# A change to a kernel

A Trainium2 kernel in raw Bass. Each change is traced through the code before it is run; then its result is given, and at the end why.

## The inputs

From the reference program:

~~~python
kernel_name = 'mk_seq_preln_d1_jaxref_r8_9fd931'
~~~

The reference program's inputs, by name, type and shape:

~~~text
L0_attn_x: float32 [16, 256, 128]
L0_attn_W_kv: float32 [128, 32]
L0_attn_g_kv: float32 [32]
L0_attn_W_kdec: float32 [32, 128]
L0_attn_W_vdec: float32 [32, 128]
L0_attn_W_q: float32 [128, 64]
L0_attn_W_qdec: float32 [64, 128]
L0_attn_W_krope: float32 [128, 512]
L0_attn_W_qrope: float32 [64, 512]
L0_attn_W_o: float32 [128, 128]
L0_ffn_phi_w: float32 [2048, 128]
L0_ffn_phi_b: float32 [2048]
L0_ffn_expert_w: float32 [64, 128, 128]
L0_ffn_expert_b: float32 [64, 128]
~~~

## The kernel

This version passes the check below. Parts that the changes do not touch are left out, as marked.

~~~python
import concourse.bass as bass
from concourse import mybir
from contextlib import ExitStack
F32 = mybir.dt.float32
F32R = mybir.dt.float32r
BF16 = mybir.dt.bfloat16
F16 = mybir.dt.float16
ALU = mybir.AluOpType
ACT = mybir.ActivationFunctionType
AX = mybir.AxisListType
BATCH, T, D = 16, 256, 128
HEADS, HD, ROPE = 16, 8, 32
QR, KVR = 64, 32
# ... lines 14 to 18 left out
TILES = BATCH * T // 128
# ... lines 20 to 23 left out
PLACES = [{(0, 1): 0, (0, 0): 1, (1, 1): 2}, {(0, 0): 0, (1, 1): 1, (0, 1): 2}]
CHUNK = 512
STEPS = BATCH * T // CHUNK
NCH = NS // 128
def wait(eng, sem, value):
    if isinstance(value, int) and value <= 0:
        return
    eng.wait_ge(sem, value)
class Chain:
    def __init__(self, eng, sem):
        self.eng, self.sem, self.per, self.n, self.base = eng, sem, None, 0, 0
    def start(self, turn):
        if self.per is None and self.n:
            self.per = self.n
        self.base, self.n = (turn * self.per if self.per else 0), 0
    def link(self, ins, meanwhile=None):
# ... lines 40 to 43 left out
        self.eng.wait_ge(self.sem, self.base + self.n)
def settle(eng, passed):
    eng.sem_inc(passed, 1)
def layernorm(dve, passed, link, src, stats, moments, var, rstd, var_ready, rstd_ready, turn, dst,
              meanwhile=(None, None, None)):
    for i in range(2):
        ins = dve.bn_stats(stats[:, i, :], src[:, i, :])
    link(ins, meanwhile[0])
    settle(dve, passed)
    for i in range(2):
        ins = dve.bn_aggr(moments[:, i, :], stats[:, i, :])
    link(ins, meanwhile[1])
    dve.tensor_scalar(var[:, :], moments[:, :, 1], LN_EPS, None, ALU.add).then_inc(var_ready, 1)
    if meanwhile[2]:
        meanwhile[2]()
    wait(dve, rstd_ready, turn)
    for i in range(2):
        ins = dve.tensor_scalar(dst[:, i, :], src[:, i, :], moments[:, i, 0:1], rstd[:, i:i + 1],
                                ALU.subtract, ALU.mult)
    return ins
def layer_kernel(nc, x, w_qkv, w_k, w_q, w_kcv, w_qc, g_kv, w_o, phi_t, phi_b, exp_w, exp_b,
                 c_ident, c_rope, c_mask, c_ones, c_same, c_dshift, c_cshift, c_expert,
                 content_d, rope_d, max_d, out):
    with ExitStack() as stack:
# ... lines 68 to 70 left out
        xn2 = sb("xn2", [128, TILES, D])
        xT2h = sb("xT2h", [128, TILES * 128], F32R)
        xT2l = sb("xT2l", [128, TILES * 128], F32R)
        ident = sb("ident", [128, 128])
# ... lines 75 to 79 left out
        attention(nc, x, w_qkv, w_k, w_q, w_kcv, w_qc, g_kv, w_o, phi_t, phi_b, c_ident, c_rope,
                  c_mask, c_ones, c_dshift, content_d, rope_d, max_d, x2, xn2, xT2h, xT2l, ident,
# ... lines 82 to 87 left out
        dispatch(nc, phi_b, exp_w, exp_b, c_cshift, c_same, c_expert, xn2, xT2h, xT2l, ident,
                 high, low, bias, shift_raw, raw, mcT, yt, sbias, shift_c, same)
        combine(nc, x2, xT2h, xT2l, ident, high, low, mcT, yt, sbias, shift_c, same, out)
def attention(nc, x, w_qkv, w_k, w_q, w_kcv, w_qc, g_kv, w_o, phi_t, phi_b, c_ident, c_rope,
              c_mask, c_ones, c_dshift, content_d, rope_d, max_d, x2, xn2, xT2h, xT2l, ident,
              raw, high, low, rot, bias, shift_raw):
    with ExitStack() as stack:
# ... lines 95 to 98 left out
        def sem(name):
            return stack.enter_context(nc.semaphore(name))
# ... lines 101 to 107 left out
        wqkv = sb("wqkv", [128, QR + KVR])
        wo = sb("wo", [128, D])
        rope = sb("rope", [128, 2, T])
# ... lines 111 to 117 left out
        stats, stats2 = sb("stats", [128, 2, 6]), sb("stats2", [128, 2, 6])
        moments, moments2 = sb("moments", [128, 2, 2]), sb("moments2", [128, 2, 2])
        rstd, rstd2 = sb("rstd", [128, 2]), sb("rstd2", [128, 2])
        xn = sb("xn", [128, 2, D])
        lat = sb("lat", [128, 2, QR + KVR])
        sq, kvn = sb("sq", [128, 2, KVR]), sb("kvn", [128, 2, KVR])
        ssum, mkv, rkv = sb("ssum", [128, 2]), sb("mkv", [128, 2]), sb("rkv", [128, 2])
        var, var2 = sb("var", [128, 2]), sb("var2", [128, 2])
# ... lines 126 to 129 left out
        x2s, xn2s = sb("x2s", [128, 2, D]), sb("xn2s", [128, 2, D])
        vp = sb("vp", [128, 2, 2, HEADS * 32 + 32])
        xT, xT2 = sb("xT", [128, T]), sb("xT2", [128, T])
        xTh, xTl = sb("xTh", [128, T], F32R), sb("xTl", [128, T], F32R)
        lT = [sb(f"lT{i}", [128, 4, 128], F32R) for i in range(2)]
        prod = sb("prod", [128, 2, 4, 2, T])
        braw, brest = sb("braw", [128, NCH]), sb("brest", [128, NCH])
        bpart = sb("bpart", [128, 3, NCH], BF16)
        rh, rl = sb("rh", [128, 2, 4 * T], F16), sb("rl", [128, 2, 4 * T], F16)
        ch, cl = sb("ch", [128, 2 * T], F16), sb("cl", [128, 2 * T], F16)
        mT = sb("mT", [2 * HEADS, T], F16)
        qs = [sb(f"qs{i}", [128, HEADS, T], F16) for i in range(2)]
        ks = [sb(f"ks{i}", [128, HEADS, T], F16) for i in range(2)]
        pt = sb("pt", [128, 2, GROUPS, 384])
        rden, outT = sb("rden", [128, T]), sb("outT", [128, T])
# ... lines 145 to 147 left out
        misc = pb("misc", [128, 512])
# ... lines 149 to 154 left out
        lat_ps, lat_read, lst_ready = sem("lat_ps"), sem("lat_read"), sem("lst_ready")
# ... lines 156 to 163 left out
        st_done, exp_done, masked, pv_done = (sem("st_done"), sem("exp_done"), sem("masked"),
                                              sem("pv_done"))
# ... lines 166 to 172 stand in the diff
        c_set, c_ln1, c_lat = sem("chain_setup"), sem("chain_ln1"), sem("chain_latent")
        c_max, c_ln2, c_norm = sem("chain_max"), sem("chain_ln2"), sem("chain_norm")
        passed_dve, passed_pool = sem("passed_dve"), sem("passed_pool")
        phi_in, b_in, bpart_ready = sem("phi_in"), sem("b_in"), sem("bpart_ready")
        bias_zero, bias_in, shift_in = sem("bias_zero"), sem("bias_in"), sem("shift_in")
        high_ready, low_ready = sem("high_ready"), sem("low_ready")
# ... lines 179 to 194 stand in the diff
            @block.sync
            def _(sp):
                def x_of(b):
                    if isinstance(b, int):
                        return x[b].rearrange("(i p) d -> p i d", p=128)
                    return x[bass.ds(b, 1)].rearrange("a (i p) d -> p (a i) d", p=128)
                for dst, src in ((ident[:, :], c_ident), (wqkv[:, :], w_qkv)):
# ... lines 202 to 210 left out
                for i in range(4):
                    sp.dma_start(craw[32 * i:32 * i + 32, 1:3, :], w_kcv).then_inc(loaded, 16)
# ... lines 213 to 219 stand in the diff
                        sp.dma_start(xt[:, par], x_of(k + 2)).then_inc(x_in[par], 16)
                    if nxt:
# ... lines 222 to 250 left out
                    if isinstance(k, int) and k == BATCH - 1:
# ... lines 252 to 254 left out
                        sp.wait_ge(rope_lo, 2 * BATCH)
# ... lines 256 to 262 left out
                    if prev:
                        if not nxt:
                            wait(sp, x2_ready, k - 1)
# ... lines 266 to 268 left out
                    if nxt:
# ... lines 270 to 276 left out
                        rotary(qs[1 - par], 1, 0, (0, 32))
                        content(qs[1 - par], 0, (0, 0, 1))
# ... lines 279 to 285 stand in the diff
            def _(pool):
                fills = [(power[:, :], -0.5), (vp[:, 0], 0.0), (vp[:, 1], 0.0)]
# ... lines 288 to 294 stand in the diff
                        pool.wait_ge(rope_hi, 2 * BATCH)
                        pool.memset(bias, 0.0).then_inc(bias_zero, 1)
                    def inverse_root(src, ready, dst, done, turn):
                        wait(pool, ready, turn)
                        pool.tensor_tensor(dst[:, :], src[:, :], power[:, :],
                                           ALU.pow).then_inc(done, 1)
# ... lines 301 to 316 left out
                    if prev:
                        causal(0)
                    if ahead:
# ... lines 320 to 325 stand in the diff
                        causal(2)
                    if nxt:
# ... lines 328 to 330 left out
                        pool.tensor_tensor(rl[:, 1, :], rot[:, 1, :], rh[:, 1, :],
                                           ALU.subtract).then_inc(rope_lo, 1)
                    if prev:
# ... lines 334 to 342 stand in the diff
            def _(act):
                def prepare():
                    act.wait_ge(loaded, 16 * LOADS)
                    act.activation(wkh, raw[:, 0:1024], ACT.Copy).then_inc(cast, 1)
                    act.activation(wqh, raw[:, 1024:], ACT.Copy).then_inc(cast, 1)
                    act.activation(wqch[:, :], craw[:, 0, :], ACT.Copy).then_inc(cast, 1)
                    act.activation(ident16[:, :], ident[:, :], ACT.Copy).then_inc(cast, 1)
# ... lines 350 to 356 stand in the diff
                        wait(act, hi_out[side], 16 * turn)
                        act.activation(rh[:, side, :], rot[:, side, :],
                                       ACT.Copy).then_inc(rope_hi, 1)
                    def exps(u):
                        wait(act, st_done, 8 * (k - 1) + u + 1)
                        wait(act, pv_done, 4 * (k - 1) + u // 2 - 1)
                        b = 2 * (u % 2)
                        act.activation(pt[:, (u // 2) % 2, b:b + 2, :], score[:, 0:2, 0:384],
                                       ACT.Exp, scale=SCALE).then_inc(exp_done, 1)
                    if prev:
                        exps(0)
                        exps(1)
                    if nxt:
                        rotary_hi(1, k + 1)
                    if prev:
                        exps(2)
                    if ahead:
# ... lines 374 to 376 left out
                        act.activation(xT[:, :], misc[:, 0:T], ACT.Copy)
                        wait(act, proj_done, UNITS * (k + 1) + 4)
                        act.activation(xTh[:, :], misc[:, 0:T], ACT.Copy).then_inc(xT_ready, 1)
# ... lines 380 to 387 stand in the diff
                                       misc[:, :], ACT.Copy).then_inc(lT_ready, 1)
                    if cur:
                        wait(act, mT_ps, k + 1)
                        act.activation(mT[:, :], misc[0:32, 0:128].bitcast(F16),
                                       ACT.Copy).then_inc(mT_ready, 1)
                        wait(act, mT_ready, k + 1)
                        act.dma_start(max_d, mT[:, :]).then_inc(m_out, 16)
                    if nxt:
                        wait(act, v_ps, k + 2)
                        wait(act, pv_done, 4 * k)
                        for i in range(2):
                            for g in range(GROUPS):
                                at = 128 * g
                                ins = act.activation(
                                    vp[:, 1 - par, i, at:at + 160].rearrange(
                                        "p (m a) -> p m a", a=40)[:, :, 0:HD],
                                    misc[:, 128 * i + 32 * g:128 * i + 32 * g + 32]
                                    .rearrange("p (m d) -> p m d", m=PER), ACT.Copy)
                        ins.then_inc(v_ready, 1)
                    if cur:
# ... lines 408 to 410 left out
                    if ahead:
                        rotary_hi(0, k + 2)
# ... lines 413 to 419 stand in the diff
                        act.activation(ch[:, :], proj[:, (UNITS - 1) % 2, :],
                                       ACT.Copy).then_inc(content_hi, 1)
                    if isinstance(k, int) and k == BATCH - 1:
# ... lines 423 to 436 stand in the diff
                setup, bias_chain = Chain(dve, c_set), Chain(dve, c_bias)
                ln1, lats = Chain(dve, c_ln1), Chain(dve, c_lat)
                maxs, ln2, norm = Chain(dve, c_max), Chain(dve, c_ln2), Chain(dve, c_norm)
# ... lines 440 to 442 left out
                def prepare():
                    dve.wait_ge(loaded, 16 * LOADS)
                    setup.link(dve.tensor_scalar(cgain[:, :, :], craw[:, 1:3, :], gain[:, 0:1],
                                                 None, ALU.mult))
                    setup.link(dve.tensor_copy(cgain_hi[:, :, :], cgain[:, :, :]))
                    dve.tensor_copy(wkcv[0:64, :, :], cgain[0:64, :, :])
                    dve.tensor_tensor(wkcv[64:128, :, :], cgain[64:128, :, :],
                                      cgain_hi[64:128, :, :].bitcast(F32), ALU.subtract)
                    dve.wait_ge(cast, 7)
                    for lo, whole, hi in ((wkl, raw[:, 0:1024], wkh), (wql, raw[:, 1024:], wqh),
# ... lines 453 to 459 stand in the diff
                        h = unit_heads(u)
                        at = slice(h[0], h[1] + 1, h[1] - h[0])
                        dve.tensor_reduce(mx[:, 0, at], score[:, 2:4, 0:128], AX.X, ALU.max)
                        dve.tensor_reduce(mx[:, 1, at], score[:, 2:4, 128:384], AX.X,
                                          ALU.max).then_inc(max_read, 1)
                    def rotate(n):
                        side, c = n // 4, n % 4
                        wait(dve, proj_done, UNITS * (k + 2) + n + 1)
                        if c == 0:
                            wait(dve, rope_sum, 2 * k + side + 3)
                        dve.tensor_tensor(prod[:, side, c], proj[:, n % 2, :]
                                          .rearrange("p (a t) -> p a t", a=2), rope[:, :, :],
                                          ALU.mult).then_inc(proj_read, 1)
                    def low_parts():
                        if nxt:
                            wait(dve, rope_hi, 2 * k + 3)
                            wait(dve, lo_out[0], 16 * (k + 1))
                            dve.tensor_tensor(rl[:, 0, :], rot[:, 0, :], rh[:, 0, :],
                                              ALU.subtract).then_inc(rope_lo, 1)
                    def second_maxima():
                        if cur:
                            maxima(1)
                    if cur:
                        maxima(0)
                    if ahead:
                        ln1.start(k + 2)
                        wait(dve, x_in[par], 16 * (pair + 2))
                        wait(dve, xT_ps, k + 2)
                        wait(dve, xn_ready, k + 2)
                        layernorm(dve, passed_dve, ln1.link, xt[:, par], stats, moments, var, rstd,
# ... lines 490 to 494 left out
                    if cur:
                        maxima(2)
                    if ahead:
# ... lines 498 to 514 stand in the diff
                        dve.tensor_tensor(lst[:, :, QR:2 * QR], q, lst[:, :, 0:QR].bitcast(F32),
# ... lines 516 to 521 stand in the diff
                    if ahead:
                        wait(dve, rkv_ready, k + 3)
                        link(dve.tensor_tensor(kvn[:, :, :], kv, rkv[:, :].unsqueeze(2)
                                               .broadcast_to([128, 2, KVR]), ALU.mult))
                        parts = lst[:, :, 2 * QR:].rearrange("p i (r a c) -> p i r a c", r=2, a=2)
                        for r in range(2):
                            ins = dve.tensor_copy(parts[:, :, r, 0], kvn[:, :, :])
                        link(ins)
                        for r in range(2):
                            ins = dve.tensor_tensor(parts[:, :, r, 1], kvn[:, :, :],
                                                    parts[:, :, r, 0].bitcast(F32), ALU.subtract)
                        ins.then_inc(lst_ready, 1)
                        if isinstance(k, int) and k == -2:
                            prepare()
# ... lines 536 to 547 stand in the diff
                        for i in range(3):
                            dve.tensor_copy(bpart[:, i, :], rest[:, :]).then_inc(bpart_ready, 1)
                            if i < 2:
                                dve.wait_ge(bpart_ready, i + 1)
                                bias_chain.link(dve.tensor_tensor(brest[:, :], rest[:, :],
                                                                  bpart[:, i, :], ALU.subtract))
                                rest = brest
                    if ahead:
                        rotate(0)
                        rotate(1)
                        rotate(2)
                        rotate(3)
                    if prev:
                        norm.start(k - 1)
                        wait(dve, pv_done, 4 * k)
                        wait(dve, y_ps, k - 1)
                        norm.link(dve.reciprocal(rden[:, :], acc[:, T:2 * T]))
                        dve.tensor_tensor(outT[:, :], acc[:, 0:T], rden[:, :],
# ... lines 566 to 590 stand in the diff
                                          ALU.subtract).then_inc(proj_read, 1)
                    if isinstance(k, int) and k == BATCH - 1:
# ... lines 593 to 608 stand in the diff
                        bank = proj[:, n % 2, :]
                        xh, xl = xTh[:, :], xTl[:, :]
                        q = lT[par][:, 0:2, :].rearrange("p a t -> p (a t)")
                        kv = lT[par][:, 2:4, :].rearrange("p a t -> p (a t)")
                        for a in range(2):
# ... lines 614 to 616 left out
                            elif n < 8:
                                w = slice(256 * (n - 4) + 128 * a, 256 * (n - 4) + 128 * a + 128)
                                passes = ((wqh[:, w], q), (wql[:, w], q))
                            elif a == 0:
                                passes = ((wqch[:, :], q), (wqcl[:, :], q))
                            else:
                                passes = ((wkcv[:, 0, :], kv),)
                            for i, (w, m) in enumerate(passes):
                                ins = pe.matmul(bank[:, T * a:T * a + T], w, m, start=(i == 0),
                                                stop=(i == len(passes) - 1))
                        ins.then_inc(proj_done, 1)
                    def keys_by_queries(u):
                        wait(pe, exp_done, 8 * (k - 1) + u)
                        for e, h in enumerate(unit_heads(u)):
                            bank = score[:, e, :]
                            for i, j in ((0, 0), (0, 1), (1, 1)):
                                at = 128 * PLACES[e][i, j]
                                ins = pe.matmul(bank[:, at:at + 128],
# ... lines 635 to 638 left out
                    def queries_by_keys(u):
                        wait(pe, max_read, 8 * k + u)
                        for e, h in enumerate(unit_heads(u)):
# ... lines 642 to 645 left out
                            for i, j, at in ((0, 0, 0), (1, 1, 128), (1, 0, 256)):
                                ins = pe.matmul(bank[:, at:at + 128],
# ... lines 648 to 651 left out
                    def weigh(g, den):
                        wait(pe, masked, 8 * (k - 1) + 2 * g + 2)
                        for i, q in ((0, 0), (0, 1), (1, 1)):
                            for j in range(GROUPS):
# ... lines 656 to 658 left out
                                at = 128 * PLACES[j % 2][i, q]
                                to = T * den + 128 * q
                                ins = pe.matmul(
                                    acc[32 * j:32 * j + 32, to:to + 128], w,
                                    pt[:, g % 2, j, at:at + 128],
# ... lines 664 to 667 left out
                    if prev:
                        wait(pe, m_in, 16 * k)
                    for u in range(8):
                        if prev:
                            keys_by_queries(u)
                        if cur:
                            if u == 0:
                                wait(pe, stack_in[par], STACKED * (pair + 1))
                            queries_by_keys(u)
# ... lines 677 to 683 stand in the diff
                            ins.then_inc(xT_ps, 1)
                        if ahead and u == 3:
                            wait(pe, xT_ready, k + 3)
                            for i in range(2):
                                ins = pe.matmul(misc[:, 96 * i:96 * i + 96],
# ... lines 689 to 691 left out
                        if prev and u >= 2:
                            if u == 2:
# ... lines 694 to 702 stand in the diff
                                        misc[:, 256 * a + 128 * i:256 * a + 128 * i + 128],
                                        lst[:, i, 128 * a:128 * a + 128].bitcast(F32),
                                        ident[:, :])
# ... lines 706 to 712 left out
                    if ahead:
# ... lines 714 to 716 left out
                    if cur:
                        wait(pe, mp_ready, k + 1)
                        if ahead:
                            wait(pe, lT_ready, k + 3)
                        else:
                            wait(pe, xT2_read, k - 1)
                        for i in range(2):
                            ins = pe.transpose(misc[0:32, 64 * i:64 * i + 64].bitcast(F16),
# ... lines 725 to 727 left out
                    if ahead:
                        project(2)
                    if prev:
                        weigh(3, 0)
                    if ahead:
                        project(3)
                    if prev:
                        weigh(3, 1)
                    if nxt:
                        if cur:
                            wait(pe, mT_ready, k + 1)
                        elif ahead:
                            wait(pe, lT_ready, k + 3)
                        for i in range(2):
                            ins = pe.matmul(misc[:, 128 * i:128 * i + 128],
# ... lines 743 to 745 left out
                    if ahead:
                        wait(pe, lT_ready, k + 3)
                        project(4)
                    if prev:
                        wait(pe, out_ready, k)
                        if nxt:
                            wait(pe, v_ready, k + 2)
                        elif cur:
                            wait(pe, mT_ready, k + 1)
                        else:
                            wait(pe, xT2_read, k - 1)
                        for i in range(2):
                            ins = pe.matmul(misc[:, 128 * i:128 * i + 128],
                                            outT[:, 128 * i:128 * i + 128], wo[:, :],
                                            start=True, stop=True)
                        ins.then_inc(y_ps, 1)
# ... lines 762 to 774 stand in the diff
             phT_h, phT_l, bias, shift_raw, xs, mcT, yt, sbias, shift_c, same):
    with ExitStack() as stack:
# ... lines 777 to 780 left out
        def sem(name):
            return stack.enter_context(nc.semaphore(name))
# ... lines 783 to 828 left out
        def steps(eng, step):
# ... lines 830 to 832 left out
            for rnd in range(2):
# ... lines 834 to 836 left out
                with eng.Fori(first, TILES // 4) as quad:
# ... lines 838 to 841 left out
        with nc.Block() as block:
            @block.sync
            def _(sp):
                def step(rnd, quad, r, make, shifts, use):
                    t = 4 * quad + r
                    u = TILES * rnd + t
                    if isinstance(u, int) and u == 4:
                        sp.wait_ge(lg_done, 1)
                    wait(sp, summed, u - 4)
                    if make is not None:
                        at = bass.ds(128 * t, 128)
                        for dst, src in ((xth[r][:, :], xT2h[:, at]), (xtl[r][:, :], xT2l[:, at])):
                            sp.dma_start(dst.bitcast(F32), src.bitcast(F32)).then_inc(d_in[r], 16)
                    if shifts is not None:
                        at = bass.ds(t - 1 + TILES * (rnd - shifts), 1)
                        sp.dma_start(xd[(r - 1) % 4][:, :], xn2[:, at, :]
                                     .rearrange("p a d -> p (a d)")).then_inc(xd_in[(r - 1) % 4], 16)
                    if isinstance(u, int) and u == 3:
                        sp.dma_start(ew[:, :, :], exp_w.rearrange("n d h -> d n h")
                                     ).then_inc(ew_in, 16)
                        sp.dma_start(eb[:, :], exp_b).then_inc(ew_in, 16)
                        sp.dma_start(e_rows[:, :, :], c_expert).then_inc(ew_in, 16)
                        sp.dma_start(rawc[:, :], c_cshift).then_inc(c_in, 16)
                        sp.dma_start(same[:, :], c_same).then_inc(c_in, 16)
                        sp.dma_start(sbias[:, :], phi_b.rearrange("(c s) -> s c", s=128),
                                     allow_slow_non_contiguous=True).then_inc(c_in, 16)
                steps(sp, step)
            @block.gpsimd
            def _(pool):
# ... lines 871 to 876 left out
                def step(rnd, quad, r, make, shifts, use):
                    t = 4 * quad + r
                    u = TILES * rnd + t
                    if make == 1:
                        cmc.start(t)
                        wait(pool, mcm_ready, t + 1)
                        wait(pool, mc_ps, t)
                        wait(pool, mcp_ready, t)
                        link = cmc.link
                        settle(pool, passed)
                        link(pool.tensor_copy(mcp[:, 0, :], mcm[:, r % 2, :]))
                        link(pool.tensor_tensor(resc[:, :], mcm[:, r % 2, :], mcp[:, 0, :],
                                                ALU.subtract))
                        settle(pool, passed)
                        link(pool.tensor_copy(mcp[:, 1, :], resc[:, :]))
                        pool.tensor_tensor(mcp[:, 2, :], resc[:, :], mcp[:, 1, :],
                                           ALU.subtract).then_inc(mcp_ready, 1)
                    if shifts is not None:
                        wait(pool, den_ready, u)
                        w = e[:, (r - 1) % 4, :].rearrange("p (n s) -> p n s", s=SLOTS)
                        pool.tensor_tensor(w, w, rden[:, (r - 1) % 2, :].unsqueeze(2)
                                           .broadcast_to([128, HALF_E, SLOTS]),
                                           ALU.mult).then_inc(scaled, 1)
# ... lines 900 to 905 left out
            def _(act):
                act.activation(identb[:, :], ident[:, :], ACT.Copy).then_inc(cast, 1)
                act.activation(shift[:, :], shift_raw, ACT.Copy).then_inc(cast, 1)
                def step(rnd, quad, r, make, shifts, use):
                    t = 4 * quad + r
                    u = TILES * rnd + t
                    if shifts is not None:
                        b = (r - 1) % 2
                        wait(act, md_ps, u)
                        wait(act, shifted, u - 2)
                        act.activation(mdT[:, b, :], tp[0:96, 0, 0:128],
                                       ACT.Copy).then_inc(mdT_ready, 1)
                        wait(act, shifted, u)
                        wait(act, summed, u - 4)
                        act.activation(e[:, (r - 1) % 4, :], lg[:, b, :],
                                       ACT.Exp).then_inc(exp_done, 1)
                        if shifts == 1:
                            tile = t - 1 + TILES * (rnd - shifts)
                            wait(act, mc_ps, tile + 1)
                            act.activation(mcT[:, bass.ds(128 * tile, 128)],
                                           tp[0:96, 1, 0:64].bitcast(BF16),
                                           ACT.Copy).then_inc(mcT_ready, 1)
                steps(act, step)
                act.wait_ge(c_in, 48)
                act.activation(shift_c[:, :], rawc[:, :], ACT.Copy).then_inc(cast, 1)
# ... lines 931 to 939 left out
                def turned(g):
                    act.wait_ge(th_ps, g + 1)
                    wait(act, y_ps, g - 1)
                    act.activation(thT[:, g % 2].rearrange("p i t -> p (i t)"), tp[:, g % 2, :],
                                   ACT.Copy).then_inc(thT_ready, 1)
# ... lines 945 to 953 left out
            def _(dve):
                cmd = Chain(dve, c_md)
                cden, cex = Chain(dve, c_den), Chain(dve, c_ex)
                def moments(half):
# ... lines 958 to 960 left out
                    cex.link(ins)
                    for i in range(8):
                        ins = dve.bn_aggr(mo[:, i, :], st[:, i, :])
                    cex.link(ins)
# ... lines 965 to 969 left out
                def step(rnd, quad, r, make, shifts, use):
                    t = 4 * quad + r
                    u = TILES * rnd + t
                    if make is not None:
                        b = r % 2
                        by_slot = lg[:, b, :].rearrange("p (n s) -> p n s", s=SLOTS)
                        by_expert = lg[:, b, :].rearrange("p (n s) -> p s n", s=SLOTS)
                        cmd.start(u)
                        wait(dve, lg_done, u + 1)
                        wait(dve, md_ps, u)
                        wait(dve, md_ready, u)
                        cmd.link(dve.tensor_reduce(md[:, :], by_slot, AX.X, ALU.max))
                        cmd.link(dve.tensor_copy(mdp[:, 0, :], md[:, :]))
                        dve.tensor_tensor(mdp[:, 1, :], md[:, :], mdp[:, 0, :].bitcast(F32),
                                          ALU.subtract).then_inc(md_ready, 1)
                        mc_t = mc[:, bass.ds(t, 1), :].rearrange("p a s -> p (a s)")
                        if make == 1:
                            wait(dve, mcm_ready, t)
                        dve.tensor_reduce(mc_t if make == 0 else mc2[:, :], by_expert, AX.X,
                                          ALU.max).then_inc(mc_read, 1)
                    if shifts is not None:
                        cden.start(u - 1)
                        wait(dve, exp_done, u)
                        wait(dve, scaled, u - 2)
                        wait(dve, den_ready, u - 1)
                        cden.link(dve.tensor_reduce(
                            den[:, :], e[:, (r - 1) % 4, :].rearrange("p (n s) -> p n s", s=SLOTS),
                            AX.X, ALU.add))
                        dve.reciprocal(rden[:, (r - 1) % 2, :], den[:, :]).then_inc(den_ready, 1)
                    if make == 1:
                        wait(dve, mc_read, u + 1)
                        wait(dve, mcp_ready, t - 1)
                        dve.tensor_tensor(mcm[:, b, :], mc2[:, :], mc_t,
                                          ALU.max).then_inc(mcm_ready, 1)
                    if rnd == 2 and r == 1:
                        moments(0)
                    if isinstance(t, int) and t == 2 and rnd > 0:
                        dve.wait_ge(summed, TILES * (use + 1))
                        dve.tensor_scalar(xs[:, HALF * use:HALF * use + HALF], xacc[:, :],
                                          CLIP_LOW, CLIP_HIGH, ALU.max,
                                          ALU.min).then_inc(xs_ready, 1)
# ... lines 1011 to 1018 left out
            def _(pe):
                pe.wait_ge(cast, 1)
                pe.wait_ge(filled, 2)
                def slots(half):
                    pe.wait_ge(xs_ready, half + 1)
                    pe.wait_ge(exp_done, 2 * TILES - 1 + half)
                    for i in range(8):
                        c = 8 * half + i
                        ins = pe.transpose(lg[:, half, 128 * i:128 * i + 128],
                                           xs[:, 128 * c:128 * c + 128], ident[:, :])
                    ins.then_inc(x_ps, 1)
                def step(rnd, quad, r, make, shifts, use):
                    t = 4 * quad + r
                    u = TILES * rnd + t
                    if shifts is not None:
                        wait(pe, md_ready, u)
                        wait(pe, mdT_ready, u - 1)
                        pe.transpose(tp[0:96, 0, 0:128],
                                     mdp[:, :, :].bitcast(F32).rearrange("p a n -> p (a n)"),
                                     ident[:, :]).then_inc(md_ps, 1)
# ... lines 1039 to 1090 left out
                def turn(g):
                    pe.wait_ge(th_ready, g + 1)
                    wait(pe, thT_ready, g - 1)
                    for i in range(4):
                        ins = pe.transpose(tp[:, g % 2, 128 * i:128 * i + 128],
                                           th[:, 4 * g + i, :], ident[:, :])
                    ins.then_inc(th_ps, 1)
                def expert(g):
                    pe.wait_ge(thT_ready, g + 1)
                    wait(pe, y_ready, g - 1)
                    for i in range(4):
                        c = 4 * g + i
                        at = slice(512 * (g % 2) + 128 * i, 512 * (g % 2) + 128 * i + 128)
                        pe.matmul(xacc[:, at], e_rows[:, c, :], eb[:, :], start=True, stop=False,
# ... lines 1105 to 1122 left out
def combine(nc, x2, xT2h, xT2l, ident, phT_h, phT_l, mcT, yt, sbias, shift, same, out):
    with ExitStack() as stack:
# ... lines 1125 to 1128 left out
        def sem(name):
            return stack.enter_context(nc.semaphore(name))
# ... lines 1131 to 1156 left out
        with nc.Block() as block:
            @block.sync
            def _(sp):
                def step(pair, par, make, use, end):
                    q = 2 * pair + par
                    if end:
                        wait(sp, res_ready, q - 1)
                        sp.dma_start(out_v[:, bass.ds(4 * (q - 2), 4), :],
                                     res[:, par]).then_inc(stored[par], 16)
# ... lines 1166 to 1169 left out
            def _(act):
                def step(pair, par, make, use, end):
                    q = 2 * pair + par
                    if end:
                        wait(act, y_ps, q - 1)
                        wait(act, t_ps, q - 2)
                        act.activation(yT[:, :], yps[:, :], ACT.Copy).then_inc(yT_ready, 1)
                    if make:
                        wait(act, y_ps, q - 1)
                        for c in range(NCH):
                            wait(act, lg_done, NCH * q + c + 1)
                            act.activation(e[par][:, c, :], lg[:, c % 4, :], ACT.Exp,
                                           bias=sbias[:, c:c + 1]).then_inc(exp_done, 1)
                steps(act, step)
            @block.vector
            def _(dve):
                adds, recs = Chain(dve, c_add), Chain(dve, c_rec)
                def step(pair, par, make, use, end):
# ... lines 1188 to 1211 left out
                    for j in range(4):
# ... lines 1213 to 1217 left out
                        if j == 1 and end:
                            wait(dve, t_ps, q - 1)
                            wait(dve, stored[par], 16 * (pair - 1))
# ... lines 1221 to 1229 left out
            def _(pe):
                def step(pair, par, make, use, end):
                    q = 2 * pair + par
                    at = bass.ds(CHUNK * q, CHUNK)
# ... lines 1234 to 1328 left out
~~~

## The check

Each version is built for the chip and then run in the instruction-level simulator with its race detector on. The run must end, and the outputs must be finite and agree with the reference within bounds. A version can fail by a data race, a semaphore race, a deadlock, NaN or inf, wrong values, a read of memory that it has not written, or a refusal by the build. The simulator fills memory that was never written with NaN and refuses most reads of bytes that still belong to an earlier tile.

## Change 1, to the kernel above

~~~diff
--- before.py
+++ after.py
@@ -166,7 +166,7 @@
         out_ready, y_ps, x2_ready = sem("out_ready"), sem("y_ps"), sem("x2_ready")
         v_ps, v_ready = sem("v_ps"), sem("v_ready")
         xn2_ready, xT2_ps, xT2_read = sem("xn2_ready"), sem("xT2_ps"), sem("xT2_read")
-        xT2_done, kept = sem("xT2_done"), sem("kept")
+        xT2_done, x2_kept, xn2_kept = sem("xT2_done"), sem("x2_kept"), sem("xn2_kept")
         var_ready, rstd_ready = sem("var_ready"), sem("rstd_ready")
         var2_ready, rstd2_ready = sem("var2_ready"), sem("rstd2_ready")
         mkv_ready, rkv_ready = sem("mkv_ready"), sem("rkv_ready")
@@ -179,16 +179,15 @@
         first_loaded, c_bias = sem("first_loaded"), sem("chain_bias")
         LOADS = 17
         def steps(eng, step):
-            step(-1, 0, False, False, False, True)
-            step(-1, 1, False, False, True, True)
-            step(0, 0, False, True, True, True)
-            step(0, 1, True, True, True, True)
-            with eng.Fori(1, BATCH // 2 - 1) as pair:
-                step(pair, 0, True, True, True, True)
-                step(pair, 1, True, True, True, True)
-            step(BATCH // 2 - 1, 0, True, True, True, False)
-            step(BATCH // 2 - 1, 1, True, True, False, False)
-            step(BATCH // 2, 0, True, False, False, False)
+            def flags(k):
+                return [0 <= k + lead < BATCH for lead in range(-2, 3)]
+            for k in range(-2, 4):
+                step(k // 2, k % 2, *flags(k))
+            with eng.Fori(2, BATCH // 2 - 1) as pair:
+                for par in range(2):
+                    step(pair, par, True, True, True, True, True)
+            for k in range(BATCH - 2, BATCH + 2):
+                step(k // 2, k % 2, *flags(k))
         def unit_heads(u):
             return [PER * (2 * (u % 2) + e) + u // 2 for e in range(2)]
         with nc.Block() as block:
@@ -213,7 +212,7 @@
                 for i in range(3):
                     sp.dma_start(gain[32 * i:32 * i + 32, :], g_kv).then_inc(loaded, 16)
                 sp.dma_start(gain[96:128, :], g_kv).then_inc(loaded, 16)
-                def step(pair, par, prev, cur, nxt, ahead):
+                def step(pair, par, late, prev, cur, nxt, ahead):
                     k = 2 * pair + par
                     if ahead and not (isinstance(k, int) and k == -2):
                         wait(sp, xn_ready, k + 1)
@@ -279,7 +278,8 @@
                         wait(sp, lo_out[1], 16 * (k + 2))
                         rotary(qs[1 - par], 1, 1, (64,))
                 steps(sp, step)
-                sp.wait_ge(kept, 2 * BATCH)
+                sp.wait_ge(x2_kept, BATCH)
+                sp.wait_ge(xn2_kept, BATCH)
                 sp.wait_ge(bias_in, 48)
                 sp.wait_ge(shift_in, 16)
             @block.gpsimd
@@ -288,7 +288,7 @@
                 for n, (place, value) in enumerate(fills):
                     pool.memset(place, value).then_inc(zeroed, 1)
                     pool.wait_ge(zeroed, n + 1)
-                def step(pair, par, prev, cur, nxt, ahead):
+                def step(pair, par, late, prev, cur, nxt, ahead):
                     k = 2 * pair + par
                     if isinstance(k, int) and k == BATCH - 1:
                         pool.wait_ge(rope_lo, 2 * BATCH)
@@ -320,6 +320,8 @@
                         inverse_root(var, var_ready, rstd, rstd_ready, k + 3)
                     if prev:
                         causal(1)
+                    if late:
+                        inverse_root(var2, var2_ready, rstd2, rstd2_ready, k - 1)
                     if ahead:
                         inverse_root(mkv, mkv_ready, rkv, rkv_ready, k + 3)
                     if prev:
@@ -334,9 +336,6 @@
                         causal(3)
                     if ahead:
                         add(0)
-                    if prev:
-                        inverse_root(var2, var2_ready, rstd2, rstd2_ready, k)
-                    if ahead:
                         add(1)
                 steps(pool, step)
             @block.scalar
@@ -350,7 +349,7 @@
                     act.activation(identb[:, :], ident[:, :], ACT.Copy).then_inc(cast, 1)
                     for i in range(2):
                         act.activation(mask[:, i, :], maskf[:, :], ACT.Copy).then_inc(cast, 1)
-                def step(pair, par, prev, cur, nxt, ahead):
+                def step(pair, par, late, prev, cur, nxt, ahead):
                     k = 2 * pair + par
                     def rotary_hi(side, turn):
                         wait(act, rope_sum, 2 * turn + side + 1)
@@ -380,8 +379,19 @@
                         if isinstance(k, int) and k == -2:
                             prepare()
                     if prev:
-                        for u in range(3, 8):
+                        for u in range(3, 6):
                             exps(u)
+                    if late:
+                        wait(act, xT2_ps, k - 1)
+                        wait(act, xT2_done, k - 2)
+                        act.activation(xT2[:, :], misc[:, 0:T], ACT.Copy)
+                        act.activation(xT2h[:, bass.ds(T * (k - 2), T)], misc[:, 0:T],
+                                       ACT.Copy).then_inc(xT2_read, 1)
+                        act.activation(xn2[:, bass.ds(2 * (k - 2), 2), :], xn2s[:, :, :],
+                                       ACT.Copy).then_inc(xn2_kept, 1)
+                    if prev:
+                        exps(6)
+                        exps(7)
                     if ahead:
                         wait(act, lT_ps, k + 3)
                         act.activation(lT[par][:, :, :].rearrange("p a t -> p (a t)"),
@@ -413,7 +423,7 @@
                     if prev:
                         wait(act, x2_ready, k)
                         act.activation(x2[:, bass.ds(2 * (k - 1), 2), :], x2s[:, :, :],
-                                       ACT.Copy).then_inc(kept, 1)
+                                       ACT.Copy).then_inc(x2_kept, 1)
                     if ahead:
                         wait(act, proj_done, UNITS * (k + 3))
                         wait(act, content_out, 32 * (k + 2))
@@ -423,14 +433,6 @@
                         act.wait_ge(phi_in, 16)
                         act.wait_ge(proj_done, UNITS * BATCH)
                         act.activation(high[:, :], raw[:, :], ACT.Copy).then_inc(high_ready, 1)
-                    if prev:
-                        wait(act, xT2_ps, k)
-                        wait(act, xT2_done, k - 1)
-                        act.activation(xT2[:, :], misc[:, 0:T], ACT.Copy)
-                        act.activation(xT2h[:, bass.ds(T * (k - 1), T)], misc[:, 0:T],
-                                       ACT.Copy).then_inc(xT2_read, 1)
-                        act.activation(xn2[:, bass.ds(2 * (k - 1), 2), :], xn2s[:, :, :],
-                                       ACT.Copy).then_inc(kept, 1)
                 steps(act, step)
             @block.vector
             def _(dve):
@@ -453,7 +455,7 @@
                                           (wqcl[:, :], craw[:, 0, :], wqch[:, :])):
                         ins = dve.tensor_tensor(lo, whole, hi.bitcast(F32), ALU.subtract)
                     ins.then_inc(weights_ready, 1)
-                def step(pair, par, prev, cur, nxt, ahead):
+                def step(pair, par, late, prev, cur, nxt, ahead):
                     k = 2 * pair + par
                     def maxima(u):
                         wait(dve, rows_done, 8 * k + u + 1)
@@ -498,17 +500,15 @@
                         wait(dve, xT_ready, k + 3)
                         dve.tensor_tensor(xTl[:, :], xT[:, :], xTh[:, :].bitcast(F32),
                                           ALU.subtract).then_inc(xTl_ready, 1)
-                    if cur:
-                        maxima(3)
-                    if ahead:
-                        lats.start(k + 2)
-                        link = lats.link
+                    def third_maxima():
+                        if cur:
+                            maxima(3)
+                    def latents():
                         wait(dve, lat_ps, k + 3)
                         wait(dve, lT_ps, k + 2)
                         dve.tensor_copy(lat[:, :, :].rearrange("p i c -> p (i c)"),
                                         misc[:, 0:2 * (QR + KVR)]).then_inc(lat_read, 1)
                         wait(dve, lat_read, k + 3)
-                        q, kv = lat[:, :, 0:QR], lat[:, :, QR:QR + KVR]
                         dve.tensor_copy(lst[:, :, 0:QR], q)
                         link(dve.tensor_tensor(sq[:, :, :], kv, kv, ALU.mult))
                         link(dve.tensor_reduce(ssum[:, :], sq[:, :, :], AX.X, ALU.add))
@@ -516,6 +516,22 @@
                                           ALU.subtract)
                         dve.tensor_scalar(mkv[:, :], ssum[:, :], 1.0 / KVR, RMS_EPS,
                                           ALU.mult, ALU.add).then_inc(mkv_ready, 1)
+                    q, kv = lat[:, :, 0:QR], lat[:, :, QR:QR + KVR]
+                    if ahead:
+                        lats.start(k + 2)
+                        link = lats.link
+                    if late:
+                        ln2.start(k - 2)
+                        wait(dve, xT2_ps, k - 2)
+                        wait(dve, xn2_kept, k - 2)
+                        layernorm(dve, passed_dve, ln2.link, x2s, stats2, moments2, var2, rstd2,
+                                  var2_ready, rstd2_ready, k - 1, xn2s,
+                                  (third_maxima, None, latents if ahead else None)
+                                  ).then_inc(xn2_ready, 1)
+                    else:
+                        third_maxima()
+                        if ahead:
+                            latents()
                     if cur:
                         maxima(4)
                         maxima(5)
@@ -536,12 +552,18 @@
                     if cur:
                         for u in range(6, 8):
                             maxima(u)
+                    if cur:
                         maxs.start(k)
                         wait(dve, max_read, 8 * (k + 1))
                         wait(dve, mT_ps, k)
                         maxs.link(dve.tensor_copy(mp[:, :, 0, :], mx[:, :, :]))
                         dve.tensor_tensor(mp[:, :, 1, :], mx[:, :, :], mp[:, :, 0, :],
                                           ALU.subtract).then_inc(mp_ready, 1)
+                    if late:
+                        wait(dve, xT2_read, k - 1)
+                        at = bass.ds(T * (k - 2), T)
+                        dve.tensor_tensor(xT2l[:, at], xT2[:, :], xT2h[:, at].bitcast(F32),
+                                          ALU.subtract).then_inc(xT2_done, 1)
                     if isinstance(k, int) and k == BATCH - 1:
                         dve.wait_ge(b_in, 16)
                         rest = braw
@@ -566,25 +588,18 @@
                                           ALU.mult).then_inc(out_ready, 1)
                     if ahead:
                         rotate(4)
+                        rotate(5)
                     if prev:
                         wait(dve, y_ps, k)
                         wait(dve, xr_in, 16 * k)
-                        wait(dve, kept, 2 * (k - 1))
+                        wait(dve, x2_kept, k - 1)
+                        wait(dve, xn2_ready, k - 1)
                         dve.tensor_tensor(x2s[:, :, :], misc[:, 0:2 * D]
                                           .rearrange("p (i d) -> p i d", i=2), xr[:, :, :],
                                           ALU.add).then_inc(x2_ready, 1)
-                    if prev:
-                        ln2.start(k - 1)
-                        wait(dve, x2_ready, k)
-                        wait(dve, xT2_ps, k - 1)
-                        layernorm(dve, passed_dve, ln2.link, x2s, stats2, moments2, var2, rstd2,
-                                  var2_ready, rstd2_ready, k, xn2s,
-                                  [lambda n=n: rotate(n) for n in range(5, 8)] if ahead else
-                                  (None, None, None)).then_inc(xn2_ready, 1)
-                    elif ahead:
-                        for n in range(5, 8):
-                            rotate(n)
-                    if ahead:
+                    if ahead:
+                        rotate(6)
+                        rotate(7)
                         wait(dve, content_hi, k + 3)
                         wait(dve, content_out, 32 * (k + 2))
                         dve.tensor_tensor(cl[:, :], proj[:, (UNITS - 1) % 2, :], ch[:, :],
@@ -593,16 +608,11 @@
                         dve.wait_ge(high_ready, 1)
                         dve.tensor_tensor(low[:, :], raw[:, :], high[:, :].bitcast(F32),
                                           ALU.subtract).then_inc(low_ready, 1)
-                    if prev:
-                        wait(dve, xT2_read, k)
-                        at = bass.ds(T * (k - 1), T)
-                        dve.tensor_tensor(xT2l[:, at], xT2[:, :], xT2h[:, at].bitcast(F32),
-                                          ALU.subtract).then_inc(xT2_done, 1)
                 steps(dve, step)
             @block.tensor
             def _(pe):
                 pe.wait_ge(first_loaded, 32)
-                def step(pair, par, prev, cur, nxt, ahead):
+                def step(pair, par, late, prev, cur, nxt, ahead):
                     k = 2 * pair + par
                     def project(n):
                         wait(pe, proj_read, UNITS * (k + 2) + max(n - 1, 0))
@@ -677,7 +687,7 @@
                         if ahead and u == 2:
                             wait(pe, xn_ready, k + 3)
                             wait(pe, v_ready, k + 1)
-                            wait(pe, xT2_read, k - 1)
+                            wait(pe, x2_ready, k - 1)
                             for i in range(2):
                                 ins = pe.transpose(misc[:, 128 * i:128 * i + 128], xn[:, i, :],
                                                    ident[:, :])
@@ -694,9 +704,22 @@
                                 wait(pe, v_ready, k)
                                 wait(pe, out_ready, k - 1)
                             weigh(u // 2 - 1, u % 2)
+                        if late and u == 5:
+                            wait(pe, xn2_ready, k - 1)
+                            if ahead:
+                                wait(pe, lat_read, k + 3)
+                            else:
+                                wait(pe, x2_ready, k - 1)
+                            for i in range(2):
+                                ins = pe.transpose(misc[:, 128 * i:128 * i + 128], xn2s[:, i, :],
+                                                   ident[:, :])
+                            ins.then_inc(xT2_ps, 1)
                         if ahead and u == 6:
                             wait(pe, lst_ready, k + 3)
-                            wait(pe, lat_read, k + 3)
+                            if late:
+                                wait(pe, xT2_read, k - 1)
+                            else:
+                                wait(pe, lat_read, k + 3)
                             for a in range(2):
                                 for i in range(2):
                                     ins = pe.transpose(
@@ -762,13 +785,6 @@
                     if ahead:
                         for n in range(5, 9):
                             project(n)
-                    if prev:
-                        wait(pe, xn2_ready, k)
-                        wait(pe, x2_ready, k)
-                        for i in range(2):
-                            ins = pe.transpose(misc[:, 128 * i:128 * i + 128], xn2s[:, i, :],
-                                               ident[:, :])
-                        ins.then_inc(xT2_ps, 1)
                 steps(pe, step)
                 pe.wait_ge(xT2_done, BATCH)
 def dispatch(nc, phi_b, exp_w, exp_b, c_cshift, c_same, c_expert, xn2, xT2h, xT2l, ident,
~~~

### Trace

1. Hunks in order.
- Semaphores: `kept` splits into `x2_kept` and `xn2_kept`.
- `steps`: new flag `late`; k runs from -2 to 17, the loop covering pairs 2 to 6.
- sync: signature; final waits on the two new semaphores.
- gpsimd: `inverse_root(var2...)` moves under `late`, after `causal(1)`, turn `k - 1`.
- scalar: the xT2/xT2h/xn2 copies move between `exps(5)` and `exps(6)`; x2 copy increments `x2_kept`.
- vector: ln2 moves to the next step, with `third_maxima` and `latents` as fillers; `xT2l` moves after `mp`; rotates 5 to 7 are placed around the x2s write; `wait(dve, x2_ready, k)` goes.
- tensor: the xn2s transposes into `misc` move to u == 5; waits on `misc` change.

2. Flags. `flags(k)` gives [late, prev, cur, nxt, ahead] = in-range tests of k-2 to k+2. k=-2: only ahead. k=2: all five. k=14: ahead false. k=15: nxt false too. k=16: late and prev. k=17: late alone. `late` is true for k=2..17, 16 times. `xT2_done` reaches 16, as `pe.wait_ge(xT2_done, BATCH)` asks; `x2_kept` and `xn2_kept` each reach 16, as sync asks. The counts agree.

3. Does the new order deadlock in a middle step, k=6? PE at u=5 waits `xn2_ready` 5. DVE reaches that after bn_stats, `maxima(3)` (rows from PE u=3), var2, `latents` (`lat_ps` from PE u=3), then `rstd2_ready` 5. Pool gives it after `causal(1)`, whose exponentials go up to `exps(3)`, before the ACT late block. PE `weigh(1,·)` precedes the transposes and needs only `causal(1)`. `queries_by_keys(5)` needs max_read 8k+5, so `maxima(4)`, which follows ln2 on DVE and waits on rows of u=4; those need only `maxima(3)`. ACT has issued `exps(3)` to `exps(5)` before it waits `xT2_ps` 5, so PE `keys_by_queries(5)` and `(6)` are fed. No cycle shows.

4. Rotate 5 stands before the x2s write. It needs `project(5)`, which PE issues after the y matmul; that matmul waits `out_ready`, incremented before `rotate(4)`. `project(5)` needs proj_read +4 (rotates 0..3) and `project(6)` needs +5. This too proceeds.

5. The `misc` bank. For ahead steps the xn2s transposes wait `lat_read` k+3, so the latent values have been read; the lT transposes wait `xT2_read` k-1. At u=2 PE waits `x2_ready` k-1, after DVE has read y. For k=14 to 17 the transposes wait `x2_ready` k-1; the mT transposes at k=14 and 15 and the y matmul at k=16 wait `xT2_read` k-1. Each overwrite of `misc` has its reader's signal.

6. Single buffers xn2s, xT2, var2, rstd2. xn2s is rewritten after `xT2_ps` k-2 and `xn2_kept` k-2, the counts after the previous late step (k=3: 1 and 1). xT2 is rewritten after `xT2_done` k-2. ACT reads xn2s after `xT2_ps` k-1, which PE raised only after `xn2_ready` k-1. Pool rewrites rstd2 only after `var2_ready` k-1, which DVE reaches after finishing its previous use. These close.

7. x2s is written by DVE at the end of step k, with waits `x2_kept` k-1 and `xn2_ready` k-1: at k=2 the latter is 1, raised by that step's ln2. Overwriting is guarded against both readers.

8. Reading x2s: `bn_stats(stats[:, i, :], src[:, i, :])` in step k reads what DVE's own tensor_tensor wrote in step k-1, signalled by `x2_ready` = k-1. The removed line was a DVE wait on that semaphore directly before layernorm. The new waits are `xT2_ps` k-2 and `xn2_kept` k-2. The Trainium skill's Vector page says the drain between VectorE instructions does not make a same-engine read-after-write safe; a semaphore is needed, and this kernel's `link` calls supply one at each such pair. Does another DVE wait carry `x2_ready` k-1 indirectly?

9. k=2 to 13, ahead: PE waits `x2_ready` k-1 before raising `xT_ps`, ACT follows with `xT_ready` k+3, and DVE waits `xT_ready` k+3 before ln2. Closed. k=14: in step 13 ACT waits `x2_ready` 13 before `content_hi`, and DVE waits that before `cl`. Closed.

10. k=15: step 14 has no `content_hi`. ACT waits `x2_ready` 14 in step 14, then issues `exps(0)` of step 15; PE `keys_by_queries(1)` waits exp_done 8·14+1, `queries_by_keys(1)` follows, and `maxima(2)` on DVE waits rows after it. Closed. k=16: in step 15 ACT waits `x2_ready` 15, then makes `high` and raises `high_ready`; DVE waits `high_ready` 1 after its x2s write. Closed, by a special case.

11. k=17: the x2s write in step 16 raises `x2_ready` to 16. After it in step 16 DVE has no printed instruction: ahead is false, k is not 15, and the xT2l block now comes earlier. Step 17 has cur, prev and ahead false, so ln2 comes directly, with `wait(dve, xT2_ps, 15)` and `wait(dve, xn2_kept, 15)`. PE raised xT2_ps 15 at u=5 of step 16, before its y matmul; ACT raised xn2_kept 15 in its late block of step 16, before its wait on `x2_ready` 16. Both values exist without the x2s write having finished. `third_maxima` is empty and runs after bn_stats anyway. PE's `x2_ready` 16 wait at u=5 of step 17 comes after `xn2_ready` 16, so after the read.

12. So the last bn_stats reads x2s right behind the write, with no completion wait between them. The dependent bn_stats is the next VectorE datapath instruction. The dropped `x2_ready` wait was covered by luck in every step but this one. It is certain on every schedule, since no semaphore carries the order.

13. Weighing: counts, `misc` handoffs and the cross-engine order hold. The one open access is the x2s read at k=17, a same-engine read-after-write, which a race detector should report before any value check matters. Expected: a data race. Some doubt remains over whether the detector orders neighbours on one engine, but the kernel's own chains speak for it demanding waits.

Verdict before the run: it fails with a data race (chance of passing: 14 in 100).

### Result

The version failed with a data race.

~~~text
RaceCondition: Single-core race (core 0)
READ(x2s) without proper synchronization with prior op WRITE(x2s) which is DVE instruction #937, but this READ is only synchronized with DVE instructions through #936.
Prior Instruction I-2585 : DVE TensorTensor wait:S[xn2_ready]>=15 out=[dt.float32@x2s_set:[[256, 128], [1, 256]]] in=[dt.float32@misc_set:[[512, 128], [1, 256]], dt.float32@xr_set:[[256, 128], [1, 256]]] op=AluOpType.add  update:S[x2_ready]++1
Current Instruction I-2588 : DVE BNStats wait:S[xn2_kept]>=15 out=[dt.float32@stats2_set:[[12, 128], [1, 6]]] in=[dt.float32@x2s_set:[[256, 128], [1, 128]]] 
~~~

## Trying a fix

Steps 11 and 12 found it: the write waits `xn2_ready` 15, so k=16, and the read waits `xn2_kept` 15, so k=17. DVE instruction #937 lies outside the read's order, through #936. The repair restores the DVE wait on `x2_ready` k-1 before `layernorm`.

~~~diff
--- before.py
+++ after.py
@@ -524,4 +524,5 @@
                         ln2.start(k - 2)
                         wait(dve, xT2_ps, k - 2)
+                        wait(dve, x2_ready, k - 1)
                         wait(dve, xn2_kept, k - 2)
                         layernorm(dve, passed_dve, ln2.link, x2s, stats2, moments2, var2, rstd2,
~~~

Step k-1 raises `x2_ready` to k-1 when its x2s write completes, so each late step, k=17 included, now reads finished data. The increment belongs to an earlier DVE instruction that does not depend on the late block, so no cycle arises, and the next increment follows this wait on the same engine. The remaining risk is a second fault in the moved `misc` handoffs that this race hid; the printed counts there agree. Chance of passing: 88 in 100.

The patched version passed the check.

The run confirms that one wait clears the reported race and that no second fault hid behind it in the simulator; the patched version was not run on a chip. The patch cures the fault: the last late step gains the missing order. By steps 9 and 10 other waits already carry it earlier, so the schedule stays whole. A DVE wait `x2_ready` k right after the x2s add would serve too.

## Why change 1 failed

A DVE read of bytes that an earlier DVE instruction wrote needs a wait that covers the write or an explicit drain between the two; the message reports a read of x2s without one.

Before the change, `wait(dve, x2_ready, k)` stood between the add and layernorm in the same step.

On a chip the harm is unclear. The skill's Vector page says the drain makes no same-engine read-after-write safe, but measured stale data at the tail of a tile and clean data after one intervening op. Here the first bn_stats reads columns 0 to 127 of 256, and the tail is read one op later. Not run.

The trace in hindsight. Steps 11 and 12 decided it, and both hold. The message does not show the `xT2_ps` wait.

Two wordings in step 8 are false. One is "directly before layernorm": in the old code `wait(dve, xT2_ps, k - 1)` stood between the `x2_ready` wait and layernorm. The other is that `link` calls supply a semaphore at each such pair: `wait(dve, lat_read, k + 3)` and `wait(dve, max_read, 8 * (k + 1))`, which are no links, order the pairs on `lat` and `mx`.

The doubt in step 13, whether the detector orders neighbours on one engine, is settled for this pair: it did not order the read behind the write without a covering wait. The patched version keeps the rest of the new schedule, which supports the deadlock and `misc` checks in steps 3 to 5 in the simulator.

Step 3 relied on the unprinted body of `causal`, steps 3 and 10 on the unprinted increment of `rows_done`, and step 9 on an unprinted ACT wait for `xT_ps`.

To carry over. When a same-engine consumer moves to the next loop step and its completion wait is dropped, look in every step for another wait that covers the write, and check the peeled first and last steps separately: the waits that cover it elsewhere may be switched off there.
